# Gated quantised context matmul and ternary-weight feed-forward with residual adds

A Trainium2 kernel in raw Bass, and a series of changes to it. Each change is traced through the code, then its result is given.

For each of two batches the kernel keeps eight row tiles of `x` in `h`, normalises and quantises them, multiplies them by a quantised context and adds the gated result back to `h`. It then does the same with a ternary weight (`C` is 4, `PIECES` 8, `WT` 16, `HELD` 8). The SP queue streams context pieces and weight halves through the four slots of `ring`, where `ring_in[i % NB]` counts landings and `ring_used[i % NB]` counts releases of item `i`, and it also loads rows, stores results and issues transposes. GPSIMD and the scalar engine quantise, the tensor engine accumulates units into four PSUM banks, and the vector engine drains them in `add_xattn` and `add_ffn`. The counters `acc_done`, `acc_free`, `ctx_ready`, `turn_done` and `stored` order the queues.

## The inputs

The reference program's inputs, by name, type and shape:

~~~text
x: float32 [2, 1024, 2048]
ctx_4096: float32 [2, 2048, 2048]
g_xattn: float32 [1]
g_ffn: float32 [1]
L0_xattn_x1_scale: float32 [1]
L0_xattn_x1_zp: float32 [1]
L0_xattn_x2_scale: float32 [1]
L0_xattn_x2_zp: float32 [1]
L0_ffn_weight: float32 [2048, 2048]
~~~

## The kernel

This version passes the check below.

~~~python
import concourse.bass as bass
from concourse import mybir
from contextlib import ExitStack
def flamingo_gated_block(nc, x, ctx, g_xattn, g_ffn, s1, z1, s2, z2, weight, out):
    f32, bf16 = mybir.dt.float32, mybir.dt.bfloat16
    i8, i16, i32 = mybir.dt.int8, mybir.dt.int16, mybir.dt.int32
    ALU, ACT, AX = mybir.AluOpType, mybir.ActivationFunctionType, mybir.AxisListType
    P = 128
    B, S, D = x.shape
    M = S // P
    K = D // P
    NC = 512
    C = D // NC
    U = C * M
    KP = 2
    PIECES = K // KP
    PW = KP * NC
    NB = 4
    WT = D // P
    TP = 3
    HELD = WT // 2
    TPC = NC // P
    EPS, FLOOR, QP = 1e-5, 1e-5, 127.0
    assert K == WT and M == 2 * NB and K * P == D and ctx.shape == (B, D, D)
    def unit(b, ffn, c, m):
        return (2 * b + ffn) * U + (c // 2) * 2 * M + (m // NB) * 2 * NB + (c % 2) * NB + m % NB
    UPPER = C * PIECES
    AGAIN = UPPER + 2 * HELD
    LATER = AGAIN + 2 * HELD
    def ctx_item(piece):
        return piece if piece < UPPER else LATER + piece - UPPER
    def turn_ln1(b, m):
        return m if b == 0 else 4 * M + m
    def turn_ln2(b, m):
        if b == 1:
            return 5 * M + m
        return M + m if m < 2 else M + TPC + m if m < NB else 2 * M + m
    def turn_w(t):
        return M + 2 + t if t < TPC else M + NB + t if t < HELD else 2 * M + t
    def times(n):
        return sum(1 for i in range(n % TP, n + 1, TP) if not turn_w(HELD) <= i <= turn_w(WT - 1))
    def turned(n):
        return 16 * (n // 2 + 1)
    def again_item(t, half):
        return AGAIN + 2 * (t - HELD) + half
    LN1_OPS, LN2_OPS, PEAK_OPS = 8, 6, 6
    x_t = x.rearrange("b (m p) d -> (b m) p d", p=P)
    out_t = out.rearrange("b (m p) d -> (b m) p d", p=P)
    ctx_t = ctx.rearrange("b (g p i) n -> b g p i n", p=P, i=KP)
    w_t = weight.rearrange("(t p) i -> t p i", p=P)
    es = ExitStack()
    with es:
        def sb(name, shape, dt):
            return es.enter_context(nc.sbuf_tensor(name, shape, dt))
        def sem(name):
            return es.enter_context(nc.semaphore(name))
        h = sb("h", [P, M, D], f32)
        lhs = sb("lhs", [P, M, K, P], bf16)
        q2 = sb("q2", [P, 2, K, NC], bf16)
        tw = sb("tw", [P, C, K, NC], bf16)
        w_held = tw[:, :, :, :].rearrange("p c k n -> p (c k n)").bitcast(f32)
        ring = sb("ring", [P, NB, PW], f32)
        ctx_i8 = sb("ctx_i8", [P, NB, PW], i8)
        tile_i8 = sb("tile_i8", [P, TP, D], i8)
        turned_i8 = sb("turned_i8", [P, 2, D // 2], i16)
        smalls = sb("smalls", [P, 360], f32)
        taken = [0]
        def small(*shape):
            n = shape[0] * (shape[1] if len(shape) > 1 else 1)
            taken[0] += n
            ap = smalls[:, taken[0] - n:taken[0]]
            return ap.rearrange("p (a n) -> p a n", n=shape[1]) if len(shape) > 1 else ap
        raw = small(6)
        th = small(2)
        dz = small(2)
        inv_s = small(2)
        two_inv = small(1)
        gain1 = small(1)
        gate2 = small(1)
        minus_dz = small(2)
        rest = small(2, 2)
        parts = small(3).bitcast(bf16).rearrange("p (i z) -> p i z", z=2)
        odd = small(2)
        odd_sum = small(1)
        odd_zero = small(1).bitcast(i32)
        stats = small(M, 6 * C)
        a1, b1 = small(M), small(M)
        a2, b2 = small(M), small(M)
        half_amax = small(M)
        gain2 = small(M)
        mv, ve, sd, rs, tsd = ([small(2 if i == 0 else 1) for _ in range(2)] for i in range(5))
        hr1 = small(1)
        hr2, nb2 = small(M), small(M)
        amax = small(2)
        inv_amax = small(1)
        w_part = small(2 * HELD + HELD)
        w_sum = small(1)
        w_all = small(1)
        w_mean = small(1)
        w_scale = small(1)
        gate_w = small(1)
        acc = [es.enter_context(nc.psum_tensor(f"acc{i}", [P, NC], f32)) for i in range(NB)]
        spare = es.enter_context(nc.psum_tensor("spare", [P, D], f32))
        gates_in = sem("gates_in")
        quant_in = sem("quant_in")
        x0_in = [sem(f"x0_in{c}") for c in range(C)]
        x_in = [sem(f"x_in{j}") for j in range(NB)]
        ring_in = [sem(f"ring_in{j}") for j in range(NB)]
        held_in = [sem(f"held_in{t}") for t in range(HELD)]
        ring_used = [sem(f"ring_used{j}") for j in range(NB)]
        consts = sem("consts")
        zero_parts = sem("zero_parts")
        tanh_done = sem("tanh_done")
        ctx_ready = sem("ctx_ready")
        ln1 = sem("ln1")
        ln2 = sem("ln2")
        row_done = sem("row_done")
        sqrt1 = sem("sqrt1")
        sqrt2 = sem("sqrt2")
        peak = sem("peak")
        half_ln = sem("half_ln")
        i8_ready = [sem(f"i8_ready{j}") for j in range(TP)]
        turn_done = [sem(f"turn_done{j}") for j in range(2)]
        lhs_x = sem("lhs_x")
        lhs_h = sem("lhs_h")
        tw_ready = sem("tw_ready")
        held_abs = sem("held_abs")
        w_steps = sem("w_steps")
        w_all_done = sem("w_all_done")
        acc_done = sem("acc_done")
        acc_free = sem("acc_free")
        gain2_done = sem("gain2_done")
        stored = [sem(f"stored{j}") for j in range(NB)]
        block = es.enter_context(nc.Block())
        def flat(ap):
            return ap.rearrange("p a n -> p (a n)")
        def converted(n):
            for b in range(B):
                for m in range(M):
                    if n == turn_ln1(b, m):
                        return lhs_x, b * M + m + 1
                    if n == turn_ln2(b, m):
                        return lhs_h, b * M + m + 1
            return tw_ready, next(t for t in range(WT) if n == turn_w(t)) + 1
        def pairs_apart(n):
            return turned_i8[:, n % 2, :].bitcast(i8).rearrange("p (g q i) -> p g i q", q=P, i=2)
        def landed(eng, i):
            eng.wait_ge(ring_in[i % NB], 16 * (i // NB + 1))
        def overwritten(eng, t):
            if t % TPC == 0:
                for n in (turn_w(t // 2), turn_w(t // 2 + 1)):
                    eng.wait_ge(i8_ready[n % TP], times(n))
        def turn(eng, n):
            if n in (turn_ln2(0, 0), turn_ln1(1, 0), turn_ln2(1, 0)):
                eng.wait_ge(turn_done[(n - 1) % 2], turned(n - 1))
            if turn_w(HELD) <= n <= turn_w(WT - 1):
                for half in range(2):
                    i = again_item(HELD + n - turn_w(HELD), half)
                    eng.wait_ge(ring_used[i % NB], i // NB + 1)
            else:
                eng.wait_ge(i8_ready[n % TP], times(n))
            if n >= 2:
                eng.wait_ge(*converted(n - 2))
            eng.dma_start_transpose(turned_i8[:, n % 2, :].rearrange("p (g q) -> p g q", q=P),
                                    tile_i8[:, n % TP, :].bitcast(i16)).then_inc(turn_done[n % 2], 16)
        @block.sync
        def _(sp):
            loads = []
            def pace(landing, value, size):
                behind = 0
                for earlier, reached, its_size in reversed(loads):
                    if behind >= 2:
                        sp.wait_ge(earlier, reached)
                        break
                    behind += its_size
                loads.append((landing, value, size))
            def load_x(b, m):
                pace(x_in[m % NB], 32 * (2 * b + m // NB + (m % NB > 0)), 2)
                if m > NB:
                    sp.wait_ge(x_in[m % NB], 32 * (2 * b + 1))
                for cols in (slice(0, PW), slice(PW, D)):
                    sp.dma_start(h[:, m, cols], x_t[b * M + m][:, cols]).then_inc(x_in[m % NB], 16)
            def load_item(i, src):
                pace(ring_in[i % NB], 16 * (i // NB + 1), 1)
                if i >= NB:
                    sp.wait_ge(ring_used[i % NB], i // NB)
                place = ring[:, i % NB, :]
                sp.dma_start(place if len(src.shape) == 2 else place.rearrange("p (k n) -> p k n", k=KP),
                             src).then_inc(ring_in[i % NB], 16)
            def load_ctx(piece):
                b, c, p = piece // (C * PIECES), piece // PIECES % C, piece % PIECES
                load_item(ctx_item(piece), ctx_t[b, p, :, :, c * NC:(c + 1) * NC])
            def load_upper(first, n):
                load_item(first + n, w_t[HELD + n // 2][:, n % 2 * PW:(n % 2 + 1) * PW])
            def load_held(t):
                pace(held_in[t], 32, 2)
                for s in range(0, D, PW):
                    sp.dma_start(w_held[:, t * D + s:t * D + s + PW], w_t[t][:, s:s + PW]).then_inc(held_in[t], 16)
            def store(b, pair, m):
                cols = slice(pair * 2 * NC, (pair + 1) * 2 * NC)
                sp.wait_ge(acc_free, NB + 1 + unit(b, 1, 2 * pair + 1, m))
                sp.dma_start(out_t[b * M + m][:, cols], h[:, m, cols]).then_inc(stored[m % NB], 16)
            for c in range(C):
                sp.dma_start(h[:, 0, c * NC:(c + 1) * NC], x_t[0][:, c * NC:(c + 1) * NC]).then_inc(x0_in[c], 16)
            for n, v in enumerate((g_xattn, g_ffn)):
                sp.dma_start(raw[:, n:n + 1], v.rearrange("(a n) -> a n", a=1).to_broadcast([P, 1])).then_inc(gates_in, 16)
            def load_pieces(first, end):
                for piece in range(first, end):
                    load_ctx(piece)
            load_pieces(0, 2)
            load_x(0, 1)
            load_pieces(2, 5)
            load_x(0, 2)
            load_pieces(5, 8)
            load_x(0, 3)
            load_pieces(8, 12)
            load_x(0, 4)
            load_pieces(12, 16)
            for m in range(NB + 1, M):
                load_x(0, m)
            load_pieces(16, 20)
            for t in range(HELD):
                load_held(t)
            load_pieces(20, 32)
            for n in range(2 * HELD - 1):
                load_upper(UPPER, n)
            turn(sp, turn_ln2(0, 0))
            load_upper(UPPER, 2 * HELD - 1)
            turn(sp, turn_ln2(0, 1))
            for n in range(NB):
                load_upper(AGAIN, n)
            for t in range(TPC):
                turn(sp, turn_w(t))
            for m in range(2, NB):
                turn(sp, turn_ln2(0, m))
            for t in range(TPC, HELD):
                turn(sp, turn_w(t))
            for m in range(NB, M):
                turn(sp, turn_ln2(0, m))
            for t in range(HELD, WT):
                if t + 2 < WT:
                    for half in range(2):
                        load_upper(AGAIN, 2 * (t + 2 - HELD) + half)
                turn(sp, turn_w(t))
                if t % 2:
                    store(0, 0, t // 2 - NB)
            load_pieces(UPPER, UPPER + PIECES)
            for half in range(2):
                for j in range(NB + 1):
                    m = half * NB + j
                    if j < NB:
                        store(0, 1, m)
                    if j:
                        sp.wait_ge(stored[j - 1], 16 * 2 * (1 + half))
                        load_x(1, m - 1)
                if half == 0:
                    load_pieces(UPPER + PIECES, UPPER + 2 * PIECES)
                    for m in range(NB, M):
                        store(0, 0, m)
            load_pieces(UPPER + 2 * PIECES, UPPER + 4 * PIECES)
            for m in range(M):
                turn(sp, turn_ln2(1, m))
            with sp.Fori(0, 2) as pair:
                with sp.Fori(0, 2) as half:
                    for j in range(NB):
                        sp.wait_ge(acc_free, pair * (2 * M) + half * (2 * NB) + (NB + 1 + unit(1, 1, 1, j)))
                        cols = bass.ds(pair * (2 * NC), 2 * NC)
                        sp.dma_start(out_t[bass.ds(half * NB + (M + j), 1), :, cols].rearrange("o p d -> p (o d)"),
                                     flat(h[:, bass.ds(half * NB + j, 1), cols])).then_inc(stored[j], 16)
            for j in range(NB):
                sp.wait_ge(stored[j], 16 * B * 4)
        @block.gpsimd
        def _(pool):
            def quant(n, tile, scale, offset):
                if n >= TP:
                    pool.wait_ge(turn_done[(n - TP) % 2], turned(n - TP))
                nc.gpsimd.tensor_scalar(tile_i8[:, n % TP, :], tile, scale, offset,
                                        ALU.mult, ALU.add).then_inc(i8_ready[n % TP], 1)
            def quant1(b, m):
                pool.wait_ge(ln1, (b * M + m + 1) * LN1_OPS)
                quant(turn_ln1(b, m), h[:, m, :], a1[:, m:m + 1], b1[:, m:m + 1])
            def quant2(b, m):
                pool.wait_ge(peak, (b * M + m + 1) * PEAK_OPS)
                quant(turn_ln2(b, m), h[:, m, :], a2[:, m:m + 1], b2[:, m:m + 1])
            def ctx_quant(piece):
                i = ctx_item(piece)
                landed(pool, i)
                if piece >= NB:
                    pool.wait_ge(ctx_ready, piece - (NB - 1))
                nc.gpsimd.tensor_scalar(ctx_i8[:, piece % NB, :], ring[:, i % NB, :], inv_s[:, 1:2], dz[:, 1:2],
                                        ALU.mult, ALU.add).then_inc(ring_used[i % NB], 1)
            def held_quant(t):
                quant(turn_w(t), w_held[:, t * D:(t + 1) * D], w_scale[:, 0:1], 0.0)
            def again_quant(t):
                n = turn_w(t)
                pool.wait_ge(turn_done[(n - TP) % 2], turned(n - TP))
                for half in range(2):
                    i = again_item(t, half)
                    landed(pool, i)
                    nc.gpsimd.tensor_scalar(tile_i8[:, n % TP, half * PW:(half + 1) * PW], ring[:, i % NB, :],
                                            w_scale[:, 0:1], 0.0, ALU.mult, ALU.add).then_inc(ring_used[i % NB], 1)
            def step(count, ins):
                count[0] += 1
                ins.then_inc(zero_parts, 1)
                pool.wait_ge(zero_parts, count[0])
            pool.wait_ge(consts, 2)
            G, n = nc.gpsimd, [0]
            step(n, G.tensor_scalar(minus_dz[:, :], dz[:, :], -1.0, 0.0, ALU.mult, ALU.add))
            step(n, G.tensor_copy(parts[:, 0, :], minus_dz[:, :]))
            step(n, G.tensor_tensor(rest[:, 0, :], minus_dz[:, :], parts[:, 0, :], ALU.subtract))
            step(n, G.tensor_copy(parts[:, 1, :], rest[:, 0, :]))
            step(n, G.tensor_tensor(rest[:, 1, :], rest[:, 0, :], parts[:, 1, :], ALU.subtract))
            step(n, G.tensor_copy(parts[:, 2, :], rest[:, 1, :]))
            step(n, G.tensor_tensor(odd[:, :], dz[:, :], dz[:, :], ALU.mult))
            step(n, G.tensor_tensor(odd_sum[:, :], odd[:, 0:1], odd[:, 1:2], ALU.add))
            step(n, G.tensor_scalar(odd_zero[:, :], odd_sum[:, :], 0.0, None, ALU.is_gt))
            for m, pieces in enumerate(((1,), (3,), (5, 7), (8, 9))):
                for piece in pieces:
                    ctx_quant(piece)
                quant1(0, m)
            for piece in range(PIECES + 2, 2 * PIECES):
                ctx_quant(piece)
            for m in range(NB, M):
                quant1(0, m)
            for piece in range(2 * PIECES, 4 * PIECES):
                ctx_quant(piece)
            for m in range(2):
                quant2(0, m)
            pool.wait_ge(w_steps, 1)
            nc.gpsimd.partition_all_reduce(w_all[:, :], w_sum[:, :], P, bass.bass_isa.ReduceOp.add).then_inc(w_all_done, 1)
            pool.wait_ge(w_steps, 3)
            for t in range(1, TPC, 2):
                held_quant(t)
            for m in range(2, NB):
                quant2(0, m)
            for t in range(TPC + 1, HELD, 2):
                held_quant(t)
            for m in range(NB, M):
                quant2(0, m)
            for t in range(HELD + 1, WT, 2):
                again_quant(t)
            for half in range(2):
                for piece in range((4 + half) * PIECES, (5 + half) * PIECES):
                    ctx_quant(piece)
                for m in range(half * NB, (half + 1) * NB):
                    quant1(1, m)
            for piece in range(6 * PIECES, 8 * PIECES):
                ctx_quant(piece)
            for m in range(M):
                quant2(1, m)
        @block.scalar
        def _(act):
            for n, v in enumerate((z1, z2, s1, s2)):
                act.dma_start(raw[:, 2 + n:3 + n], v.rearrange("(a n) -> a n", a=1).to_broadcast([P, 1])).then_inc(quant_in, 16)
            act.wait_ge(gates_in, 2 * 16)
            nc.scalar.activation(th[:, :], raw[:, 0:2], ACT.Tanh).then_inc(tanh_done, 1)
            def ctx_quant(piece):
                i = ctx_item(piece)
                landed(act, i)
                if piece >= NB:
                    act.wait_ge(ctx_ready, piece - (NB - 1))
                nc.scalar.activation(ctx_i8[:, piece % NB, :], ring[:, i % NB, :], ACT.Identity,
                                     bias=dz[:, 1:2], scale=inv_s[:, 1:2]).then_inc(ring_used[i % NB], 1)
            def ctx_bf(piece):
                i, chunk, p = ctx_item(piece), piece // PIECES, piece % PIECES
                act.wait_ge(ring_used[i % NB], i // NB + 1)
                if chunk >= 2:
                    act.wait_ge(acc_done, unit((chunk - 2) // C, 0, (chunk - 2) % C, M - 1) + 1)
                nc.scalar.activation(flat(q2[:, chunk % 2, p * KP:(p + 1) * KP, :]), ctx_i8[:, piece % NB, :],
                                     ACT.Copy).then_inc(ctx_ready, 1)
            def ctx_chunk(chunk):
                for p in range(PIECES):
                    ctx_bf(chunk * PIECES + p)
            def deviation1(b, m):
                act.wait_ge(ln1, (b * M + m) * LN1_OPS + 3)
                nc.scalar.activation(sd[0][:, :], ve[0][:, :], ACT.Sqrt).then_inc(sqrt1, 1)
            def deviation2(b, m):
                act.wait_ge(ln2, (b * M + m) * LN2_OPS + 2)
                nc.scalar.activation(sd[1][:, :], ve[1][:, :], ACT.Sqrt).then_inc(sqrt2, 1)
            def halve(b, m):
                t = b * M + m
                act.wait_ge(ln2, (t + 1) * LN2_OPS)
                if t == 0:
                    act.wait_ge(held_abs, HELD)
                for s in range(2):
                    if t:
                        act.wait_ge(peak, (t - 1) * PEAK_OPS + s + 1)
                    cols = slice(s * PW, (s + 1) * PW)
                    nc.scalar.activation(spare[:, cols], h[:, m, cols], ACT.Identity,
                                         bias=nb2[:, m:m + 1], scale=hr2[:, m:m + 1]).then_inc(half_ln, 1)
            def ln_h_bf(b, m):
                n = turn_ln2(b, m)
                act.wait_ge(turn_done[n % 2], turned(n))
                act.wait_ge(acc_done, unit(b, 0, C - 1, m) + 1)
                nc.scalar.activation(lhs[:, m, :, :].rearrange("p (g i) q -> p g i q", i=2), pairs_apart(n),
                                     ACT.Copy).then_inc(lhs_h, 1)
            def upper_sum(*halves):
                for n in halves:
                    i = UPPER + n
                    landed(act, i)
                    place = ring[:, i % NB, :]
                    nc.scalar.activation(place, place, ACT.Abs, accum_out=w_part[:, n:n + 1]).then_inc(ring_used[i % NB], 1)
            def held_sum(t):
                act.wait_ge(held_in[t], 32)
                if t:
                    act.wait_ge(held_abs, t)
                nc.scalar.activation(spare[:, :], w_held[:, t * D:(t + 1) * D], ACT.Abs,
                                     accum_out=w_part[:, 2 * HELD + t:2 * HELD + t + 1]).then_inc(held_abs, 1)
            def held_quant(t):
                n = turn_w(t)
                act.wait_ge(turn_done[(n - TP) % 2], turned(n - TP))
                act.wait_ge(w_steps, 3)
                nc.scalar.activation(tile_i8[:, n % TP, :], w_held[:, t * D:(t + 1) * D], ACT.Identity,
                                     scale=w_scale[:, 0:1]).then_inc(i8_ready[n % TP], 1)
            def again_quant(t):
                n = turn_w(t)
                act.wait_ge(turn_done[(n - TP) % 2], turned(n - TP))
                for half in range(2):
                    i = again_item(t, half)
                    landed(act, i)
                    nc.scalar.activation(tile_i8[:, n % TP, half * PW:(half + 1) * PW], ring[:, i % NB, :], ACT.Identity,
                                         scale=w_scale[:, 0:1]).then_inc(ring_used[i % NB], 1)
            def weight_bf(t):
                c = t // TPC
                overwritten(act, t)
                n = turn_w(t)
                act.wait_ge(turn_done[n % 2], turned(n))
                nc.scalar.activation(tw[:, c, :, t % TPC * P:(t % TPC + 1) * P].rearrange("p (g i) q -> p g i q", i=2),
                                     pairs_apart(n), ACT.Sign).then_inc(tw_ready, 1)
            act.wait_ge(consts, 2)
            ctx_quant(0)
            deviation1(0, 0)
            ctx_bf(0)
            ctx_bf(1)
            ctx_quant(2)
            turn(act, turn_ln1(0, 0))
            ctx_bf(2)
            deviation1(0, 1)
            ctx_bf(3)
            ctx_quant(4)
            ctx_bf(4)
            turn(act, turn_ln1(0, 1))
            ctx_quant(6)
            deviation1(0, 2)
            ctx_bf(5)
            ctx_bf(6)
            ctx_bf(7)
            turn(act, turn_ln1(0, 2))
            ctx_bf(8)
            deviation1(0, 3)
            ctx_bf(9)
            ctx_bf(10)
            turn(act, turn_ln1(0, 3))
            ctx_bf(11)
            deviation1(0, 4)
            for piece in range(12, 16):
                ctx_bf(piece)
            turn(act, turn_ln1(0, NB))
            deviation1(0, NB + 1)
            for m in range(NB + 2, M):
                deviation1(0, m)
                turn(act, turn_ln1(0, m - 1))
            turn(act, turn_ln1(0, M - 1))
            for t in range(HELD - 2):
                held_sum(t)
            ctx_chunk(2)
            for t in range(HELD - 2, HELD):
                held_sum(t)
            ctx_chunk(3)
            upper_sum(*range(6))
            for m in range(NB):
                deviation2(0, m)
                upper_sum(6 + 3 * m)
                halve(0, m)
                upper_sum(*range(7 + 3 * m, min(9 + 3 * m, 2 * HELD)))
            for m in range(2):
                ln_h_bf(0, m)
                held_quant(2 * m)
            for t in range(TPC):
                weight_bf(t)
            held_quant(TPC)
            ln_h_bf(0, 2)
            for m in range(NB, M):
                deviation2(0, m)
                if m == NB:
                    ln_h_bf(0, 3)
                    held_quant(TPC + 2)
                halve(0, m)
            ln_h_bf(0, NB)
            again_quant(HELD)
            for m in range(NB + 1, M):
                ln_h_bf(0, m)
            for t in range(HELD, WT, 2):
                if t + 2 < WT:
                    again_quant(t + 2)
                weight_bf(t)
                weight_bf(t + 1)
            for half in range(2):
                ctx_chunk(4 + half)
                for j in range(NB):
                    m = half * NB + j
                    deviation1(1, m)
                    turn(act, turn_ln1(1, m))
            ctx_chunk(6)
            ctx_chunk(7)
            for m in range(M):
                deviation2(1, m)
                halve(1, m)
                if m >= 2:
                    ln_h_bf(1, m - 2)
            for m in range(M - 2, M):
                ln_h_bf(1, m)
        @block.tensor
        def _(pe):
            pe.wait_ge(zero_parts, 9)
            other_zero = pe.value_load(odd_zero[0:1, 0:1], min_val=0, max_val=1)
            def zero_point_terms(bank, m, cc):
                with pe.Fori(0, K) as k:
                    mk = lhs[:, bass.ds(m, 1), bass.ds(k, 1), :].rearrange("p a b n -> p (a b n)")
                    ck = q2[:, bass.ds(cc, 1), bass.ds(k, 1), :].rearrange("p a b n -> p (a b n)")
                    ones = [[parts[:, i, z:z + 1] for i in range(3)] for z in range(2)]
                    for i in range(3):
                        nc.tensor.matmul(bank, ones[0][i].to_broadcast([P, P]), ck, start=False, stop=False)
                        nc.tensor.matmul(bank, mk, ones[1][i].to_broadcast([P, NC]), start=False, stop=False)
                        for o in range(3):
                            nc.tensor.matmul(bank, ones[0][i].to_broadcast([P, P]), ones[1][o].to_broadcast([P, NC]),
                                             start=False, stop=False)
            for b in range(B):
                with pe.Fori(0, 2) as pair, pe.Fori(0, 2) as half, pe.Fori(0, 2) as cc:
                    for j in range(NB):
                        m = half * NB + j
                        pe.wait_ge(lhs_x, half * NB + (b * M + j + 1))
                        pe.wait_ge(acc_free, pair * (2 * M) + half * (2 * NB) + cc * NB + (unit(b, 0, 0, j) + 1))
                        for k in range(K):
                            if j == 0 and k % KP == 0:
                                pe.wait_ge(ctx_ready, pair * (2 * PIECES) + cc * PIECES + (b * C * PIECES + k // KP + 1))
                            if k == K - 1:
                                with pe.If(other_zero != 0):
                                    zero_point_terms(acc[j][:, :], m, cc)
                            done = nc.tensor.matmul(acc[j][:, :], flat(lhs[:, bass.ds(m, 1), k, :]), flat(q2[:, bass.ds(cc, 1), k, :]),
                                                    start=(k == 0), stop=(k == K - 1))
                        done.then_inc(acc_done, 1)
                with pe.Fori(0, 2) as pair, pe.Fori(0, 2) as half, pe.Fori(0, 2) as cc:
                    for j in range(NB):
                        m = half * NB + j
                        if b == 0 and j == 0:
                            pe.wait_ge(tw_ready, pair * (2 * TPC) + cc * TPC + TPC)
                        pe.wait_ge(lhs_h, half * NB + (b * M + j + 1))
                        pe.wait_ge(acc_free, pair * (2 * M) + half * (2 * NB) + cc * NB + (unit(b, 1, 0, j) + 1))
                        for k in range(K):
                            done = nc.tensor.matmul(acc[j][:, :], flat(lhs[:, bass.ds(m, 1), k, :]),
                                                    flat(tw[:, bass.ds(pair * 2 + cc, 1), k, :]),
                                                    start=(k == 0), stop=(k == K - 1))
                        done.then_inc(acc_done, 1)
        @block.vector
        def _(dve):
            V = nc.vector
            def step(count, s, ins):
                count[0] += 1
                ins.then_inc(s, 1)
                dve.wait_ge(s, count[0])
            V.memset(gate_w[:, :], 0.0).then_inc(acc_free, NB)
            dve.wait_ge(quant_in, 4 * 16)
            n_const = [0]
            step(n_const, consts, V.tensor_scalar(dz[:, :], raw[:, 2:4], -128.0, None, ALU.add))
            step(n_const, consts, V.reciprocal(inv_s[:, :], raw[:, 4:6]))
            step(n_const, consts, V.tensor_scalar(two_inv[:, :], inv_s[:, 0:1], 2.0, None, ALU.mult))
            def gains():
                dve.wait_ge(tanh_done, 1)
                n = n_const
                step(n, consts, V.tensor_scalar(gain1[:, :], th[:, 0:1], raw[:, 4:5], raw[:, 5:6], ALU.mult, ALU.mult))
                step(n, consts, V.tensor_scalar(gate2[:, :], th[:, 1:2], 2.0 / QP, None, ALU.mult))
            def half_rstd(n, s, i, out, done, count):
                dve.wait_ge(done, count)
                step(n, s, V.reciprocal(rs[i][:, :], sd[i][:, :]))
                step(n, s, V.scalar_tensor_tensor(out=tsd[i][:, :], in0=rs[i][:, :], scalar=ve[i][:, 0:1],
                                                  in1=sd[i][:, :], op0=ALU.mult, op1=ALU.add))
                step(n, s, V.reciprocal(out, tsd[i][:, :]))
            def ln_x_var(b, m):
                if b or m:
                    dve.wait_ge(x_in[m % NB], 32 * (2 * b + m // NB + (1 if m % NB else 0)))
                n = [(b * M + m) * LN1_OPS]
                for c in range(C):
                    if b == m == 0:
                        dve.wait_ge(x0_in[c], 16)
                    last = V.bn_stats(stats[:, m, 6 * c:6 * c + 6], h[:, m, c * NC:(c + 1) * NC])
                step(n, ln1, last)
                step(n, ln1, V.bn_aggr(mv[0][:, :], stats[:, m, :]))
                step(n, ln1, V.tensor_scalar(ve[0][:, :], mv[0][:, 1:2], EPS, None, ALU.add))
            def ln_x_scale(b, m):
                n = [(b * M + m) * LN1_OPS + 3]
                half_rstd(n, ln1, 0, hr1[:, :], sqrt1, b * M + m + 1)
                step(n, ln1, V.tensor_scalar(a1[:, m:m + 1], hr1[:, :], two_inv[:, 0:1], None, ALU.mult))
                step(n, ln1, V.scalar_tensor_tensor(out=b1[:, m:m + 1], in0=mv[0][:, 0:1], scalar=a1[:, m:m + 1], in1=dz[:, 0:1],
                                                    op0=ALU.mult, op1=ALU.subtract, reverse1=True))
            def ln_h_var(b, m):
                n = [(b * M + m) * LN2_OPS]
                dve.wait_ge(row_done, b * M + m + 1)
                step(n, ln2, V.bn_aggr(mv[1][:, :], stats[:, m, :]))
                step(n, ln2, V.tensor_scalar(ve[1][:, :], mv[1][:, 1:2], EPS, None, ALU.add))
            def ln_h_scale(b, m):
                n = [(b * M + m) * LN2_OPS + 2]
                half_rstd(n, ln2, 1, hr2[:, m:m + 1], sqrt2, b * M + m + 1)
                step(n, ln2, V.tensor_scalar(nb2[:, m:m + 1], mv[1][:, 0:1], hr2[:, m:m + 1], -1.0, ALU.mult, ALU.mult))
            def ln_h_max(b, m):
                t = b * M + m
                for s in range(2):
                    dve.wait_ge(half_ln, 2 * t + s + 1)
                    V.tensor_reduce(amax[:, s:s + 1], spare[:, s * PW:(s + 1) * PW], AX.X, ALU.max,
                                    apply_absolute_value=True).then_inc(peak, 1)
            def ln_h_peak(b, m):
                n = [(b * M + m) * PEAK_OPS + 2]
                dve.wait_ge(peak, n[0])
                step(n, peak, V.scalar_tensor_tensor(out=half_amax[:, m:m + 1], in0=amax[:, 0:1], scalar=FLOOR / 2,
                                                     in1=amax[:, 1:2], op0=ALU.max, op1=ALU.max))
                step(n, peak, V.reciprocal(inv_amax[:, :], half_amax[:, m:m + 1]))
                step(n, peak, V.tensor_scalar(a2[:, m:m + 1], hr2[:, m:m + 1], inv_amax[:, 0:1], QP, ALU.mult, ALU.mult))
                step(n, peak, V.tensor_scalar(b2[:, m:m + 1], nb2[:, m:m + 1], inv_amax[:, 0:1], QP, ALU.mult, ALU.mult))
            def ln_x_bf(b, m):
                n = turn_ln1(b, m)
                dve.wait_ge(turn_done[n % 2], turned(n))
                V.tensor_copy(lhs[:, m, :, :].rearrange("p (g i) q -> p g i q", i=2), pairs_apart(n)).then_inc(lhs_x, 1)
            def weight_bf(t):
                c = t // TPC
                overwritten(dve, t)
                n = turn_w(t)
                dve.wait_ge(turn_done[n % 2], turned(n))
                V.tensor_scalar(tw[:, c, :, t % TPC * P:(t % TPC + 1) * P].rearrange("p (g i) q -> p g i q", i=2),
                                pairs_apart(n), 1.0, -1.0, ALU.min, ALU.max).then_inc(tw_ready, 1)
            def add_xattn(b, c, m):
                u = unit(b, 0, c, m)
                hc = h[:, m, c * NC:(c + 1) * NC]
                dve.wait_ge(acc_done, u + 1)
                V.scalar_tensor_tensor(out=hc, in0=acc[m % NB][:, :], scalar=gain1[:, 0:1], in1=hc,
                                       op0=ALU.mult, op1=ALU.add).then_inc(acc_free, 1)
                dve.wait_ge(acc_free, u + NB + 1)
                last = V.bn_stats(stats[:, m, 6 * c:6 * c + 6], hc)
                if c == C - 1:
                    last.then_inc(row_done, 1)
            def add_ffn(b, c, m, u=None):
                if u is None:
                    u, hc, gain = unit(b, 1, c, m), h[:, m, c * NC:(c + 1) * NC], gain2[:, m:m + 1]
                    bank = acc[m % NB]
                    if c == 0:
                        V.tensor_scalar(gain, half_amax[:, m:m + 1], gate_w[:, 0:1], None, ALU.mult).then_inc(gain2_done, 1)
                        dve.wait_ge(gain2_done, b * M + m + 1)
                dve.wait_ge(acc_done, u + 1)
                V.scalar_tensor_tensor(out=hc, in0=bank[:, :], scalar=gain, in1=hc,
                                       op0=ALU.mult, op1=ALU.add).then_inc(acc_free, 1)
            w_n = [0]
            def weight_sum():
                dve.wait_ge(held_abs, HELD)
                for j in range(NB):
                    dve.wait_ge(ring_used[j], AGAIN // NB)
                step(w_n, w_steps, V.tensor_reduce(w_sum[:, :], w_part[:, :], AX.X, ALU.add))
            def weight_scale():
                dve.wait_ge(w_all_done, 1)
                step(w_n, w_steps, V.tensor_scalar(w_mean[:, :], w_all[:, :], 1.0 / (D * D), EPS, ALU.mult, ALU.max))
                step(w_n, w_steps, V.reciprocal(w_scale[:, :], w_mean[:, :]))
                step(w_n, w_steps, V.tensor_scalar(gate_w[:, :], w_mean[:, :], gate2[:, 0:1], None, ALU.mult))
            A, Z = range(NB), range(NB, M)
            def ln_h_step(b, m):
                ln_h_var(b, m)
                if m % NB:
                    ln_h_max(b, m - 1)
                ln_h_scale(b, m)
                if m % NB:
                    ln_h_peak(b, m - 1)
            def ln_h_last(b, m):
                ln_h_max(b, m)
                ln_h_peak(b, m)
            def ln_x(b, m):
                ln_x_var(b, m)
                ln_x_scale(b, m)
            for m in A:
                ln_x(0, m)
                if m == 0:
                    gains()
                else:
                    ln_x_bf(0, m - 1)
            add_xattn(0, 0, 0)
            ln_x(0, 4)
            ln_x_bf(0, NB - 1)
            add_xattn(0, 0, 1)
            add_xattn(0, 0, 2)
            ln_x(0, 5)
            add_xattn(0, 0, 3)
            ln_x(0, 6)
            ln_x_bf(0, 4)
            ln_x_var(0, 7)
            add_xattn(0, 1, 0)
            ln_x_scale(0, 7)
            ln_x_bf(0, 5)
            add_xattn(0, 1, 1)
            ln_x_bf(0, 6)
            add_xattn(0, 1, 2)
            ln_x_bf(0, 7)
            add_xattn(0, 1, 3)
            for c in (0, 1):
                for m in Z:
                    add_xattn(0, c, m)
            for m in A:
                add_xattn(0, 2, m)
            for m in A:
                add_xattn(0, 3, m)
                ln_h_step(0, m)
            weight_sum()
            add_xattn(0, 2, NB)
            weight_scale()
            for m in Z[1:]:
                add_xattn(0, 2, m)
            for m in Z:
                add_xattn(0, 3, m)
                if m == NB:
                    ln_h_last(0, NB - 1)
            ln_h_step(0, NB)
            weight_bf(TPC)
            weight_bf(TPC + 1)
            add_ffn(0, 0, 0)
            ln_h_last(0, NB)
            weight_bf(TPC + 2)
            weight_bf(TPC + 3)
            add_ffn(0, 0, 1)
            ln_h_var(0, NB + 1)
            ln_h_scale(0, NB + 1)
            for m in range(2, NB):
                add_ffn(0, 0, m)
                ln_h_step(0, NB + m)
            add_ffn(0, 1, 0)
            ln_h_last(0, M - 1)
            for m in A[1:]:
                add_ffn(0, 1, m)
            for m in Z:
                add_ffn(0, 0, m)
            for m in Z:
                add_ffn(0, 1, m)
            for c in (2, 3):
                for m in A:
                    add_ffn(0, c, m)
            for m in Z:
                add_ffn(0, 2, m)
                ln_x(1, m - NB)
                if m >= NB + 2:
                    ln_x_bf(1, m - NB - 2)
            for m in Z:
                add_ffn(0, 3, m)
                if m < NB + 2:
                    ln_x_bf(1, m - NB + 2)
            for m in A[:NB - 1]:
                add_xattn(1, 0, m)
            ln_x_var(1, NB)
            add_xattn(1, 0, NB - 1)
            ln_x_scale(1, NB)
            ln_x_var(1, NB + 1)
            add_xattn(1, 1, 0)
            ln_x_scale(1, NB + 1)
            ln_x_var(1, NB + 2)
            add_xattn(1, 1, 1)
            ln_x_scale(1, NB + 2)
            ln_x_bf(1, NB)
            ln_x_var(1, NB + 3)
            add_xattn(1, 1, 2)
            ln_x_scale(1, NB + 3)
            ln_x_bf(1, NB + 1)
            add_xattn(1, 1, 3)
            ln_x_bf(1, NB + 2)
            add_xattn(1, 0, NB)
            ln_x_bf(1, NB + 3)
            for m in Z[1:]:
                add_xattn(1, 0, m)
            for m in Z:
                add_xattn(1, 1, m)
            for m in A:
                add_xattn(1, 2, m)
            for m in A:
                add_xattn(1, 3, m)
                ln_h_step(1, m)
            add_xattn(1, 2, NB)
            ln_h_last(1, NB - 1)
            for m in Z[1:]:
                add_xattn(1, 2, m)
            for m in Z:
                add_xattn(1, 3, m)
                ln_h_step(1, m)
            add_ffn(1, 0, 0)
            ln_h_last(1, M - 1)
            for m in A[1:]:
                add_ffn(1, 0, m)
            for m in A:
                add_ffn(1, 1, m)
            for c in (0, 1):
                for m in Z:
                    add_ffn(1, c, m)
            for half in (A, Z):
                for c in (2, 3):
                    for m in half:
                        add_ffn(1, c, m)
_INS = ["x", "ctx_4096", "g_xattn", "g_ffn", "L0_xattn_x1_scale", "L0_xattn_x1_zp", "L0_xattn_x2_scale",
        "L0_xattn_x2_zp", "L0_ffn_weight"]
def kernel(**inputs):
    import numpy as np
    import concourse.bacc as bacc
    from concourse.bass_utils import run_bass_kernel_spmd
    nc = bacc.Bacc("TRN2", target_bir_lowering=False, num_devices=1, dynamic_dma_scratch_size=64)
    arrays, args = {}, []
    for name in _INS:
        a = np.ascontiguousarray(inputs[name])
        arrays[f"in_{name}"] = a
        args.append(nc.dram_tensor(f"in_{name}", a.shape, mybir.dt.from_np(a.dtype), kind="ExternalInput").ap())
    shape = np.asarray(inputs["x"]).shape
    out = nc.dram_tensor("out", shape, mybir.dt.float32, kind="ExternalOutput").ap()
    flamingo_gated_block(nc, args[0], args[1], args[2], args[3], args[4], args[5], args[6], args[7], args[8], out)
    return run_bass_kernel_spmd(nc, [arrays], core_ids=[0]).results[0]["out"]
~~~

## The check

Each version is built for the chip and then run in the instruction-level simulator with its race detector on. The run must end, and the outputs must be finite and agree with the reference within bounds. A version can fail by a data race (a PSUM bank conflict among them), a semaphore race, a deadlock, NaN or inf, wrong values, a read of memory that it has not written, or a refusal by the build. The simulator fills memory that was never written with NaN and refuses most reads of bytes that still belong to an earlier tile.

## Change 1, to the kernel above

~~~diff
--- before.py
+++ after.py
@@ -245,18 +245,20 @@
                 if t % 2:
                     store(0, 0, t // 2 - NB)
             load_pieces(UPPER, UPPER + PIECES)
-            for half in range(2):
-                for j in range(NB + 1):
-                    m = half * NB + j
-                    if j < NB:
+            def replace(first, end):
+                for m in range(first, end + 1):
+                    if m < end:
                         store(0, 1, m)
-                    if j:
-                        sp.wait_ge(stored[j - 1], 16 * 2 * (1 + half))
+                    if m > first:
+                        sp.wait_ge(stored[(m - 1) % NB], 16 * (2 + (m - 1) // NB * 2))
                         load_x(1, m - 1)
-                if half == 0:
-                    load_pieces(UPPER + PIECES, UPPER + 2 * PIECES)
-                    for m in range(NB, M):
-                        store(0, 0, m)
+            replace(0, NB)
+            for m in range(NB, M):
+                store(0, 0, m)
+            load_pieces(UPPER + PIECES, UPPER + PIECES + NB)
+            replace(NB, NB + 2)
+            load_pieces(UPPER + PIECES + NB, UPPER + 2 * PIECES)
+            replace(NB + 2, M)
             load_pieces(UPPER + 2 * PIECES, UPPER + 4 * PIECES)
             for m in range(M):
                 turn(sp, turn_ln2(1, m))
@@ -737,15 +739,19 @@
             for c in (2, 3):
                 for m in A:
                     add_ffn(0, c, m)
-            for m in Z:
-                add_ffn(0, 2, m)
-                ln_x(1, m - NB)
-                if m >= NB + 2:
-                    ln_x_bf(1, m - NB - 2)
-            for m in Z:
-                add_ffn(0, 3, m)
-                if m < NB + 2:
-                    ln_x_bf(1, m - NB + 2)
+            for m in A[:NB - 1]:
+                add_ffn(0, 2, NB + m)
+                ln_x(1, m)
+            add_ffn(0, 2, M - 1)
+            ln_x_bf(1, 0)
+            add_ffn(0, 3, NB)
+            ln_x(1, NB - 1)
+            ln_x_bf(1, 1)
+            add_ffn(0, 3, NB + 1)
+            add_ffn(0, 3, NB + 2)
+            ln_x_bf(1, 2)
+            add_ffn(0, 3, NB + 3)
+            ln_x_bf(1, 3)
             for m in A[:NB - 1]:
                 add_xattn(1, 0, m)
             ln_x_var(1, NB)
~~~

The change replaces the SP queue's loop of late batch 0 stores and batch 1 loads with a `replace` helper that interleaves them differently with context pieces, and reorders `add_ffn`, `ln_x` and `ln_x_bf` on the vector engine. Two things are to be checked: whether each `stored` threshold covers every store reading the `h` row that `load_x` overwrites, and whether the queues' waits form no cycle.

`store(0, 0, m)` in the weight loop gives `stored[0]` to `stored[3]` 16 each. `replace(0, NB)` adds `store(0, 1, m)`, so 32 counts both stores of a row, and the threshold for rows 0 to 3 is `16 * 2`. The third store on each semaphore, `store(0, 0, m)` for rows 4 to 7, is issued after those waits. Rows 4 to 7 wait for `16 * 4` = 64 with exactly four stores issued. Each threshold therefore means that every store issued so far on that semaphore has ended.

`store(0, 1, m)` for rows 0 to 3 awaits `acc_free` 57 to 60, from `add_ffn(0, 3, m)` ahead of every `ln_x(1, m)`. Row 4 awaits 65; the vector engine gets there through `ln_x(1, m)` for rows 0 to 2 and `ln_x_bf(1, 0)`. Those need rows and pieces 32 to 39, which SP has loaded.

`ln_x(1, NB - 1)` follows `ln_x_bf(1, 0)`, which the scalar queue's turn of row 2 awaits. Pieces 44 to 47 need pieces 40 to 43 quantised, after `quant1(1, 3)`, and row 3 is loaded. No wait closes a circle.

Verdict: it passes the check.

Result: the version passed the check.

## Change 2, on top of change 1

~~~diff
--- before.py
+++ after.py
@@ -739,19 +739,15 @@
             for c in (2, 3):
                 for m in A:
                     add_ffn(0, c, m)
-            for m in A[:NB - 1]:
-                add_ffn(0, 2, NB + m)
-                ln_x(1, m)
-            add_ffn(0, 2, M - 1)
-            ln_x_bf(1, 0)
-            add_ffn(0, 3, NB)
-            ln_x(1, NB - 1)
-            ln_x_bf(1, 1)
-            add_ffn(0, 3, NB + 1)
-            add_ffn(0, 3, NB + 2)
-            ln_x_bf(1, 2)
-            add_ffn(0, 3, NB + 3)
-            ln_x_bf(1, 3)
+            for m in Z:
+                add_ffn(0, 2, m)
+                ln_x(1, m - NB)
+                if m >= NB + 2:
+                    ln_x_bf(1, m - NB - 2)
+            for m in Z:
+                add_ffn(0, 3, m)
+                if m < NB + 2:
+                    ln_x_bf(1, m - NB + 2)
             for m in A[:NB - 1]:
                 add_xattn(1, 0, m)
             ln_x_var(1, NB)
~~~

The change puts the vector engine's `add_ffn`, `ln_x` and `ln_x_bf` calls back into two loops over `Z`, keeping the SP queue's `replace` order. Two things are to be checked: whether each `ln_x_bf(1, m)` overwrites `lhs` only after the last matmul reading that row, and whether the `add_ffn` calls that `store(0, 1, m)` awaits never depend on loads queued behind that store.

Row `m` of `lhs`, for `m` 0 to 3, is last read in batch 0 by unit(0, 1, 3, `m`), which is unit 52 + `m`. `add_ffn(0, 3, m)` over `A` waits for `acc_done` 53 + `m`, an increment that the unit's last matmul carries. Both `Z` loops stand after those calls on the vector queue, so each `ln_x_bf(1, m)` in them writes `lhs` once the reads have ended. Rows 4 to 7 are converted later, after `add_ffn(0, 3, m)` over `Z`.

`store(0, 1, 4)` awaits `acc_free` 65, from `add_ffn(0, 3, 4)` behind the whole first loop. That loop needs rows 0 to 3, loaded by `replace(0, NB)`, and the scalar queue's `ctx_chunk(4)`, whose pieces 32 to 39 were loaded before. `ln_x(1, 3)` needs the turn of row 2 issued, which awaits `ln_x_bf(1, 0)`, already done at `m` = 6.

`store(0, 1, 6)` and `store(0, 1, 7)` need `ln_x_bf(1, 3)`, and so `quant1(1, 3)` and `ln_x_bf(1, 1)`. Pieces 44 to 47, queued before them, need pieces 40 to 43 quantised, after `quant1(1, 3)`. Every awaited load stands ahead of the store.

Verdict: it passes the check.

Result: the version passed the check.

## Change 3, on top of change 2

~~~diff
--- before.py
+++ after.py
@@ -26,9 +26,14 @@
         return (2 * b + ffn) * U + (c // 2) * 2 * M + (m // NB) * 2 * NB + (c % 2) * NB + m % NB
     UPPER = C * PIECES
     AGAIN = UPPER + 2 * HELD
-    LATER = AGAIN + 2 * HELD
+    MIXED = WT - PIECES // 2
+    def again_item(t, half):
+        return AGAIN + 2 * (t - HELD) + half + (2 * (t - MIXED) if t > MIXED else 0)
     def ctx_item(piece):
-        return piece if piece < UPPER else LATER + piece - UPPER
+        if piece < UPPER:
+            return piece
+        p = piece - UPPER
+        return again_item(MIXED + p // 2, 0) + 2 + p % 2 if p < PIECES else AGAIN + 2 * HELD + p
     def turn_ln1(b, m):
         return m if b == 0 else 4 * M + m
     def turn_ln2(b, m):
@@ -244,21 +249,18 @@
                 turn(sp, turn_w(t))
                 if t % 2:
                     store(0, 0, t // 2 - NB)
-            load_pieces(UPPER, UPPER + PIECES)
+            load_pieces(UPPER + PIECES, UPPER + 2 * PIECES)
             def replace(first, end):
                 for m in range(first, end + 1):
                     if m < end:
                         store(0, 1, m)
                     if m > first:
-                        sp.wait_ge(stored[(m - 1) % NB], 16 * (2 + (m - 1) // NB * 2))
+                        sp.wait_ge(stored[(m - 1) % NB], 16 * 2 * (1 + (m - 1) // NB))
                         load_x(1, m - 1)
             replace(0, NB)
             for m in range(NB, M):
                 store(0, 0, m)
-            load_pieces(UPPER + PIECES, UPPER + PIECES + NB)
-            replace(NB, NB + 2)
-            load_pieces(UPPER + PIECES + NB, UPPER + 2 * PIECES)
-            replace(NB + 2, M)
+            replace(NB, M)
             load_pieces(UPPER + 2 * PIECES, UPPER + 4 * PIECES)
             for m in range(M):
                 turn(sp, turn_ln2(1, m))
~~~

The change adds a second `again_item` and a new `ctx_item` numbering, drops the SP load of pieces `UPPER` to `UPPER + PIECES` after the weight loop, and merges the later `replace` calls. Two things are to be checked: whether every item that `ctx_quant` awaits on `ring_in` is loaded by SP, and whether the `again_item` bound when `ctx_item` runs keeps all item numbers distinct.

GPSIMD still runs `ctx_quant` on pieces 32 to 39, but SP's first load after the weight loop is piece 40. Piece 38 has item 64, and `landed` asks `ring_in[0]` for 272. Slot 0 has 16 loads, 256, up to item 60. The next, item 72, waits for `ring_used[0]` at 18, and the eighteenth release is `ctx_quant(38)` itself: a circle. GPSIMD reaches piece 34 four calls sooner, and the break stands there.

Python binds `again_item` to the later definition, `return AGAIN + 2 * (t - HELD) + half`, so `ctx_item` gives pieces 32 to 39 the items 58 to 65. Items 58 to 63 are also weight halves of tiles 13 to 15. For piece 34, item 60, `landed` asks 256, which tile 14's first half supplies, and `ctx_ready` 31 is from batch 0.

Slot 0 has 15 releases through item 56. The scalar engine's `again_quant(14)` gives one more, and so does `ctx_quant(34)`; no wait orders these two. SP's `turn` of tile 14 waits for `ring_used[0]` at 16, so GPSIMD's release can satisfy it before `tile_i8` is written.

Verdict: it fails with a semaphore race.

Result: the version failed with a semaphore race.

~~~text
SemaphoreRace: Pool (I-837) increments semaphore 122:ring_used0 from 16 to 17 and is not ordered after SP (I-372)'s wait for it >= 16, which can be met by Activation (I-1293) (incremented it to 16) and also by this update: on hardware the wait may pass after either.
~~~

## Change 4, on top of change 1

This one passes the check and is taken as given; some later changes start from it.

~~~diff
--- before.py
+++ after.py
@@ -26,9 +26,14 @@
         return (2 * b + ffn) * U + (c // 2) * 2 * M + (m // NB) * 2 * NB + (c % 2) * NB + m % NB
     UPPER = C * PIECES
     AGAIN = UPPER + 2 * HELD
-    LATER = AGAIN + 2 * HELD
+    MIXED = WT - PIECES // 2
+    def again_item(t, half):
+        return AGAIN + 2 * (t - HELD) + half + (2 * (t - MIXED) if t > MIXED else 0)
     def ctx_item(piece):
-        return piece if piece < UPPER else LATER + piece - UPPER
+        if piece < UPPER:
+            return piece
+        p = piece - UPPER
+        return again_item(MIXED + p // 2, 0) + 2 + p % 2 if p < PIECES else AGAIN + 2 * HELD + p
     def turn_ln1(b, m):
         return m if b == 0 else 4 * M + m
     def turn_ln2(b, m):
@@ -41,8 +46,6 @@
         return sum(1 for i in range(n % TP, n + 1, TP) if not turn_w(HELD) <= i <= turn_w(WT - 1))
     def turned(n):
         return 16 * (n // 2 + 1)
-    def again_item(t, half):
-        return AGAIN + 2 * (t - HELD) + half
     LN1_OPS, LN2_OPS, PEAK_OPS = 8, 6, 6
     x_t = x.rearrange("b (m p) d -> (b m) p d", p=P)
     out_t = out.rearrange("b (m p) d -> (b m) p d", p=P)
@@ -190,8 +193,14 @@
             def load_ctx(piece):
                 b, c, p = piece // (C * PIECES), piece // PIECES % C, piece % PIECES
                 load_item(ctx_item(piece), ctx_t[b, p, :, :, c * NC:(c + 1) * NC])
-            def load_upper(first, n):
-                load_item(first + n, w_t[HELD + n // 2][:, n % 2 * PW:(n % 2 + 1) * PW])
+            def load_upper(t, half, again):
+                load_item(again_item(t, half) if again else UPPER + 2 * (t - HELD) + half,
+                          w_t[t][:, half * PW:(half + 1) * PW])
+            def load_again(t):
+                for half in range(2):
+                    load_upper(t, half, True)
+                if t >= MIXED:
+                    load_pieces(UPPER + 2 * (t - MIXED), UPPER + 2 * (t - MIXED) + 2)
             def load_held(t):
                 pace(held_in[t], 32, 2)
                 for s in range(0, D, PW):
@@ -222,13 +231,14 @@
             for t in range(HELD):
                 load_held(t)
             load_pieces(20, 32)
-            for n in range(2 * HELD - 1):
-                load_upper(UPPER, n)
-            turn(sp, turn_ln2(0, 0))
-            load_upper(UPPER, 2 * HELD - 1)
+            for t in range(HELD, WT):
+                load_upper(t, 0, False)
+                if t == WT - 1:
+                    turn(sp, turn_ln2(0, 0))
+                load_upper(t, 1, False)
             turn(sp, turn_ln2(0, 1))
-            for n in range(NB):
-                load_upper(AGAIN, n)
+            for t in (HELD, HELD + 1):
+                load_again(t)
             for t in range(TPC):
                 turn(sp, turn_w(t))
             for m in range(2, NB):
@@ -239,26 +249,22 @@
                 turn(sp, turn_ln2(0, m))
             for t in range(HELD, WT):
                 if t + 2 < WT:
-                    for half in range(2):
-                        load_upper(AGAIN, 2 * (t + 2 - HELD) + half)
+                    load_again(t + 2)
                 turn(sp, turn_w(t))
                 if t % 2:
                     store(0, 0, t // 2 - NB)
-            load_pieces(UPPER, UPPER + PIECES)
+            load_pieces(UPPER + PIECES, UPPER + 2 * PIECES)
             def replace(first, end):
                 for m in range(first, end + 1):
                     if m < end:
                         store(0, 1, m)
                     if m > first:
-                        sp.wait_ge(stored[(m - 1) % NB], 16 * (2 + (m - 1) // NB * 2))
+                        sp.wait_ge(stored[(m - 1) % NB], 16 * 2 * (1 + (m - 1) // NB))
                         load_x(1, m - 1)
             replace(0, NB)
             for m in range(NB, M):
                 store(0, 0, m)
-            load_pieces(UPPER + PIECES, UPPER + PIECES + NB)
-            replace(NB, NB + 2)
-            load_pieces(UPPER + PIECES + NB, UPPER + 2 * PIECES)
-            replace(NB + 2, M)
+            replace(NB, M)
             load_pieces(UPPER + 2 * PIECES, UPPER + 4 * PIECES)
             for m in range(M):
                 turn(sp, turn_ln2(1, m))
@@ -340,12 +346,17 @@
             for m in range(NB, M):
                 quant2(0, m)
             for t in range(HELD + 1, WT, 2):
+                if t > MIXED:
+                    for piece in range(2):
+                        ctx_quant(UPPER + 2 * (t - 1 - MIXED) + piece)
                 again_quant(t)
-            for half in range(2):
-                for piece in range((4 + half) * PIECES, (5 + half) * PIECES):
-                    ctx_quant(piece)
-                for m in range(half * NB, (half + 1) * NB):
-                    quant1(1, m)
+                if t > MIXED:
+                    for piece in range(2):
+                        ctx_quant(UPPER + 2 * (t - MIXED) + piece)
+            for piece in range(5 * PIECES, 6 * PIECES):
+                ctx_quant(piece)
+            for m in range(M):
+                quant1(1, m)
             for piece in range(6 * PIECES, 8 * PIECES):
                 ctx_quant(piece)
             for m in range(M):
@@ -495,14 +506,15 @@
             for t in range(HELD, WT, 2):
                 if t + 2 < WT:
                     again_quant(t + 2)
-                weight_bf(t)
-                weight_bf(t + 1)
-            for half in range(2):
-                ctx_chunk(4 + half)
-                for j in range(NB):
-                    m = half * NB + j
-                    deviation1(1, m)
-                    turn(act, turn_ln1(1, m))
+                for i in (t, t + 1):
+                    weight_bf(i)
+                    if i >= MIXED:
+                        for p in range(2):
+                            ctx_bf(UPPER + 2 * (i - MIXED) + p)
+            ctx_chunk(5)
+            for m in range(M):
+                deviation1(1, m)
+                turn(act, turn_ln1(1, m))
             ctx_chunk(6)
             ctx_chunk(7)
             for m in range(M):
~~~

## Change 5, on top of change 2

~~~diff
--- before.py
+++ after.py
@@ -245,16 +245,16 @@
                 if t % 2:
                     store(0, 0, t // 2 - NB)
             load_pieces(UPPER, UPPER + PIECES)
+            for m in range(NB, M):
+                store(0, 0, m)
             def replace(first, end):
                 for m in range(first, end + 1):
                     if m < end:
                         store(0, 1, m)
                     if m > first:
-                        sp.wait_ge(stored[(m - 1) % NB], 16 * (2 + (m - 1) // NB * 2))
+                        sp.wait_ge(stored[(m - 1) % NB], 16 * (3 + (m - 1) // NB))
                         load_x(1, m - 1)
             replace(0, NB)
-            for m in range(NB, M):
-                store(0, 0, m)
             load_pieces(UPPER + PIECES, UPPER + PIECES + NB)
             replace(NB, NB + 2)
             load_pieces(UPPER + PIECES + NB, UPPER + 2 * PIECES)
~~~

The change moves the `store(0, 0, m)` calls for rows `NB` to `M` ahead of `replace(0, NB)` and makes `replace` wait for `16 * (3 + (m - 1) // NB)` on `stored`. Two things are to be checked: whether those stores' `acc_free` waits can be met at their new place, and whether the threshold guarantees both stores of a row ended before `load_x` rewrites `h`.

The moved `store(0, 0, m)` for rows 4 to 7 awaits `acc_free` at `NB + 1 + unit(b, 1, 1, m)`, that is 49 to 52. `add_ffn(0, 1, m)` over `Z` supplies it. On the vector queue those calls precede `add_ffn` of chunks 2 and 3 over `A`, and all of them precede `ln_x(1, 0)`, the first call that needs a batch 1 row. The `store(0, 1, 0)` that follows awaits 57. So the moved stores ask for smaller counts than the next store, and nothing that SP loads behind them feeds those counts.

`stored[j]` now receives `store(0, 0, j)`, then the upper row's first store, then `store(0, 1, j)`: 48 in total when `replace` waits for row `j`. The threshold `16 * (3 + 0)` is 48, and the fourth store is not yet issued, so all 16 increments of each of the three must have arrived.

For rows 4 to 7, `store(0, 1, m)` makes four, and `16 * (3 + 1)` is 64, again the full sum. Both stores of the row have ended reading `h` when `load_x(1, m - 1)` writes it.

Verdict: it passes the check.

Result: the version passed the check.

## Change 6, on top of change 4

~~~diff
--- before.py
+++ after.py
@@ -253,18 +253,19 @@
                 turn(sp, turn_w(t))
                 if t % 2:
                     store(0, 0, t // 2 - NB)
-            load_pieces(UPPER + PIECES, UPPER + 2 * PIECES)
-            def replace(first, end):
-                for m in range(first, end + 1):
-                    if m < end:
+            load_pieces(UPPER, UPPER + PIECES)
+            for half in range(2):
+                for j in range(NB + 1):
+                    m = half * NB + j
+                    if j < NB:
                         store(0, 1, m)
-                    if m > first:
-                        sp.wait_ge(stored[(m - 1) % NB], 16 * 2 * (1 + (m - 1) // NB))
+                    if j:
+                        sp.wait_ge(stored[j - 1], 16 * 2 * (1 + half))
                         load_x(1, m - 1)
-            replace(0, NB)
-            for m in range(NB, M):
-                store(0, 0, m)
-            replace(NB, M)
+                if half == 0:
+                    load_pieces(UPPER + PIECES, UPPER + 2 * PIECES)
+                    for m in range(NB, M):
+                        store(0, 0, m)
             load_pieces(UPPER + 2 * PIECES, UPPER + 4 * PIECES)
             for m in range(M):
                 turn(sp, turn_ln2(1, m))
~~~

The change replaces the SP tail after the weight loop with the two-half loop, which calls `load_pieces(UPPER, UPPER + PIECES)` first and loads the next chunk after the first four `load_x` calls. Two things are to be checked: whether the scalar queue's `ctx_chunk(5)` before `deviation1(1, 0)` leaves SP able to reach that chunk, and whether each piece enters `ring` exactly once, matching `ring_in`.

`ctx_chunk(5)` needs pieces 40 to 47, which SP loads after `store(0, 1, m)` and `load_x(1, m)` for rows 0 to 3. Those stores await `acc_free` 57 to 60, from `add_ffn(0, 3, m)` over `A`, ahead of `ln_x(1, 0)` on the vector queue. Nothing there needs `deviation1(1, 0)`, so that place closes no circle.

`load_again` has already loaded pieces 32 to 39 in the weight loop, as items 58, 59, 62, 63, 66, 67, 70 and 71. The tail's `load_pieces(UPPER, UPPER + PIECES)` loads them again under the same numbers. Slot 2 then holds item 70, piece 38, and its reader `ctx_quant(38)` raises `ring_used[2]` to 18. The reload of piece 32, item 58, goes into slot 2 and waits for `ring_used[2]` at only 14; SP had waited for 17 to load item 70.

SP's last wait on GPSIMD is the turn of tile 15, at 18 on `ring_used[0]` and `ring_used[1]`. `again_quant(15)` gives those before `ctx_quant(38)`. The reload can overwrite slot 2 under that read. It also puts `ring_in[2]` a load ahead for later pieces, but the overwrite comes first.

Verdict: it fails with a data race.

Result: the version failed with a data race.

~~~text
RaceCondition: Single-core race (core 0)
WRITE(ring) without proper synchronization with prior op READ(ring) which is Pool instruction #80, but this WRITE is only synchronized with Pool instructions through #79. The current op is SDMA packets on HWDGE queue of SP (qSPDynamicHW) engines 0,1,2,3,4,5,6,7,8,9,10,11,12,13,14,15 (#136 on engine 0).
Prior Instruction I-897 :  PL TensorScalarPtr wait:S[ctx_ready]>=35 out=[dt.int8@ctx_i8_set+2048:[[4096, 128], [1, 1024]]] in=[dt.float32@ring_set+2048:[[4096, 128], [1, 1024]], dt.float32@smalls_set+11:[[360, 128], [1, 1]], dt.float32@smalls_set+9:[[360, 128], [1, 1]]] op0=AluOpType.mult reverse0=False op1=AluOpType.add reverse1=False apply_transpose=False is_tensor_scalar_addr=False is_scalar_tensor_tensor=False is_tensor_tensor_scan=False negate_second_output=False  update:S[ring_used2]++1
[cut]
~~~

## Change 7, on top of change 4

~~~diff
--- before.py
+++ after.py
@@ -46,6 +46,8 @@
         return sum(1 for i in range(n % TP, n + 1, TP) if not turn_w(HELD) <= i <= turn_w(WT - 1))
     def turned(n):
         return 16 * (n // 2 + 1)
+    def again_item(t, half):
+        return AGAIN + 2 * (t - HELD) + half
     LN1_OPS, LN2_OPS, PEAK_OPS = 8, 6, 6
     x_t = x.rearrange("b (m p) d -> (b m) p d", p=P)
     out_t = out.rearrange("b (m p) d -> (b m) p d", p=P)
~~~

The change adds, after `turned`, a second definition of `again_item` that returns `AGAIN + 2 * (t - HELD) + half`. Two things are to be checked: whether the item numbers of weight halves and context pieces stay distinct and in SP load order under the definition that `ctx_item` and `load_again` call, and whether `ring_used` waits still keep `load_item` from overwriting an unread `ring` slot.

Both definitions of `again_item` stand in one function, so the later one is what `ctx_item` and `load_again` call. Tiles 13 to 15 get items 58 to 63. `ctx_item` gives piece 32 `again_item(12, 0) + 2` = 58, and pieces 32 to 39 the items 58 to 65. Six numbers belong to a weight half and a piece at once, and `load_again(13)` starts at 58 after `load_again(12)` has used 56 to 59.

At `t` = 10, SP loads piece 32 into slot 2 after `ring_used[2]` reaches 14. At `t` = 11 it loads tile 13's first half, also item 58, into slot 2, and the guard is again `ring_used[2]` at 14, already true. `ctx_quant(32)` need not have run.

`pace` walks back over items 59 and 58 and waits only for item 57, on `ring_in[1]`. By then SP has not waited for `ring_in[2]` at 240, piece 32's landing. The Trainium skill, page "DMA: Bandwidth & Descriptors", says that two DMAs are not ordered by sharing a queue or engine. Two transfers write the same slot with no order between them.

Verdict: it fails with a data race.

Result: the version failed with a data race.

~~~text
RaceCondition: Single-core race (core 0)
WRITE(ring) without proper synchronization with prior op WRITE(ring) that updates ring_in2 to 240, but this WRITE only waited on ring_in2 >= 224. Both are SDMA packets (numbered per (queue, engine) ring, over the whole run, in the order their producers registered them): prior is packets on HWDGE queue of SP (qSPDynamicHW) engines 0,1,2,3,4,5,6,7,8,9,10,11,12,13,14,15 (#113 on engine 0); current is packets on HWDGE queue of SP (qSPDynamicHW) engines 0,1,2,3,4,5,6,7,8,9,10,11,12,13,14,15 (#116 on engine 0): same ring (engine 0), but no packet from #113 up to (not including) #116 carries DMB or W [cut]
[cut]
~~~

## Change 8, to the kernel above

~~~diff
--- before.py
+++ after.py
@@ -26,9 +26,14 @@
         return (2 * b + ffn) * U + (c // 2) * 2 * M + (m // NB) * 2 * NB + (c % 2) * NB + m % NB
     UPPER = C * PIECES
     AGAIN = UPPER + 2 * HELD
-    LATER = AGAIN + 2 * HELD
+    MIXED = WT - PIECES // 2
+    def again_item(t, half):
+        return AGAIN + 2 * (t - HELD) + half + (2 * (t - MIXED) if t > MIXED else 0)
     def ctx_item(piece):
-        return piece if piece < UPPER else LATER + piece - UPPER
+        if piece < UPPER:
+            return piece
+        p = piece - UPPER
+        return again_item(MIXED + p // 2, 0) + 2 + p % 2 if p < PIECES else AGAIN + 2 * HELD + p
     def turn_ln1(b, m):
         return m if b == 0 else 4 * M + m
     def turn_ln2(b, m):
~~~

The change removes `LATER`, adds `MIXED` and an `again_item` ahead of the existing one, and numbers the first eight batch 1 pieces in `ctx_item` through `again_item`, leaving every engine's order as it was. Two things are to be checked: whether `ring_in` and `ring_used` counts for those pieces match the order in which SP loads them, and whether weight halves and pieces never share an item number.

The older `again_item` stands further down and rebinds the name, so `ctx_item` computes `AGAIN + 2 * (t - HELD) + half` and gives pieces 32 to 39 the items 58 to 65. SP loads weight halves under 58 to 63 in the weight loop and these pieces only after it. For piece 34, item 60, `landed` asks `ring_in[0]` for 256, which tile 14's first half supplies; `ctx_ready` 31 comes from batch 0. `ctx_quant(34)` can run before its piece is loaded.

Items 58 to 63 are thus shared. Slot 0 has 15 releases through item 56. Item 60 is released by the scalar engine's `again_quant(14)` and also by `ctx_quant(34)`. GPSIMD gets to the latter after `again_quant(15)`, which needs the turn of tile 12 and items 62 and 63, none of which needs `again_quant(14)`.

SP's `turn` of tile 14 waits for `ring_used[0]` at 16. Either release can be the sixteenth. The pieces' late loads also overwrite slots under `ctx_quant`, but SP issues them after this wait.

Verdict: it fails with a semaphore race.

Result: the version failed with a semaphore race.

~~~text
SemaphoreRace: Pool (I-861) increments semaphore 122:ring_used0 from 16 to 17 and is not ordered after SP (I-372)'s wait for it >= 16, which can be met by Activation (I-1317) (incremented it to 16) and also by this update: on hardware the wait may pass after either.
~~~
